# A change to a kernel

A Trainium2 kernel in raw Bass. Each change is traced through the code before it is run; then its result is given, and at the end why.

## The inputs

From the reference program:

~~~python
kernel_name = 'mk_cond_resid_d1_seqx_r2_44c137'
~~~

The reference program's inputs, by name, type and shape:

~~~text
x: float32 [8, 512, 512]
cond_64: float32 [8, 64]
L0_cond_wt: float32 [8, 512]
L0_cond_wg: float32 [8, 64]
L0_cond_w_gate: float32 [8, 512, 256]
L0_cond_w_up: float32 [8, 512, 256]
L0_cond_w_down: float32 [8, 256, 512]
L0_cond_sw_gate: float32 [512, 512]
L0_cond_sw_up: float32 [512, 512]
L0_cond_sw_down: float32 [512, 512]
~~~

## The kernel

This version passes the check below. Parts that the changes do not touch are left out, as marked.

~~~python
import concourse.bass as bass
from concourse import mybir
from contextlib import ExitStack
P = 128
T, H, NE, M, SM, G = 4096, 512, 8, 256, 512, 64
KH = H // P
KM = M // P
KS = SM // P
TOPK = 2
GT = 512
NG = T // GT
TPG = GT // P
NC = T // P
EARLY = 3
U = 4
TILES = T * TOPK // P + NE - 1
TURNS = -(-TILES // U)
LAST = TILES - (TURNS - 1) * U
SLOPE = 0.01
SG, SU, SD, FIRST_E = 0, 1, 2, 3
CHUNKS = FIRST_E + 2 * NE
GU_PART = KH * 2 * M
DN_PART = KM * H
E_SIZE = 2 * (GU_PART + DN_PART)
def gu(e):
    return FIRST_E + 2 * e
# ... lines 27 to 41 stand in the diff
LAST_E = NE - 1
PIECES = KH + KM
def split_count(n):
    return n + 1
C_ID, C_TRI, C_IOTA, C_REV, C_SCAN, C_TOK, C_W = 0, 128, 256, 384, 392, 648, 680
def moe_kernel(nc, x, xT, wtT, wgT, condT, w_gate, w_up, w_down, sw_gate, sw_up, sw_down, consts, out):
    F32, F32R, F16, BF16, I32 = (mybir.dt.float32, mybir.dt.float32r, mybir.dt.float16, mybir.dt.bfloat16,
# ... lines 49 to 53 left out
    with ctx:
        def sb(name, shape, dt=F32):
            return ctx.enter_context(nc.sbuf_tensor(name, shape, dt))
        def under(name, shape, dt):
            with nc.sbuf_tensor(name, shape, dt) as t:
# ... lines 59 to 64 left out
        AHEAD = U - 1
        X_AHEAD = U
# ... lines 67 to 70 left out
        assert U == KH
        YW = 2 * TPG
        YB = 4
        slot_rows = nc.dram_tensor("slot_rows", (TILES * P, H), F32, kind="Internal").ap()
        ht_late = under("ht_late", [P, 2, KS, GT], F32R)
        wexp = sb("wexp", [P, NE * E_SIZE // 2])
        wexp16 = wexp[:, :].bitcast(F16)
        swgu = sb("swgu", [P, 2, 2, KH, SM], F16)
        swd = sb("swd", [P, 2, KS, H], F32R)
        def gu_part(e, part):
            at = e * E_SIZE + part * GU_PART
            return wexp16[:, at:at + GU_PART]
        def dn_part(e, part):
            at = e * E_SIZE + 2 * GU_PART + part * DN_PART
            return wexp16[:, at:at + DN_PART]
        cst = sb("cst", [P, C_W])
# ... lines 87 to 90 left out
        cond_sb = sb("cond_sb", [G, NG])
        bias_sb = sb("bias_sb", [NE, NG])
        pos = sb("pos", [P, TOPK, NC], I32)
        wts = sb("wts", [P, TOPK, NC])
# ... lines 95 to 97 left out
        idx_e = sb("idx_e", [P, U], I32)
        idx_c = sb("idx_c", [P, YW, TOPK], I32)
        row_h = sb("row_h", [P, 2 * TOPK, NC], F16)
        tok_h = sb("tok_h", [P, NC], F16)
        squares = sb("squares", [P, CHUNKS + 1])
        sq_all = sb("sq_all", [P, CHUNKS + 1])
        half_exp = sb("half_exp", [P, CHUNKS + 1], I32)
        scale = sb("scale", [P, CHUNKS + 1])
        inv = sb("inv", [P, CHUNKS + 1])
        x_squares = sb("x_squares", [P, NG])
# ... lines 108 to 110 left out
        h_sq = sb("h_sq", [P, U])
        h_exp = sb("h_exp", [P, U], I32)
        h_scale = sb("h_scale", [P, U])
        h_inv = sb("h_inv", [P, U])
        y_scale = sb("y_scale", [P, U])
        X = CHUNKS
        acc = sb("acc", [P, EARLY * TPG, H])
        xa = acc[:, (EARLY - 1) * TPG:EARLY * TPG, :]
        xb = sb("xb", [P, KH * GT])
        xhl_early = xb[:, :].bitcast(F16).rearrange("p (s k t) -> p s k t", s=2, k=KH)
        xrow3 = sb("xrow3", [P, H])
        xrow = [home.bitcast(F16).rearrange("p (s h) -> p s h", s=2)
                for home in (xb[:, 0:512], xb[:, 512:1024], xrow3[:, :])]
        gs_t = sb("gs_t", [P, 1024])
        gs = gs_t[:, :].rearrange("p (b t) -> p b t", b=2)
        ge = gs_t[:, 0:512].rearrange("p (b t) -> p b t", b=2)
        hrow = gs_t[:, 512:1024].bitcast(F16).rearrange("p (b s m) -> p b s m", b=2, s=2)
        lt = gs_t[0:NE, :].rearrange("p (b t) -> p b t", b=2)
        ht_early = under("ht_early", [P, 2, KS, GT], F32R)
        htx = sb("htx", [P, 2 * KS * GT])
        xhl_late = htx[:, 0:2048].bitcast(F16).rearrange("p (s k t) -> p s k t", s=2, k=KH)
# ... lines 132 to 143 stand in the diff
        def flat(v):
            return v.rearrange("p c h -> p (c h)")
        def stage(n):
            if n < 2:
                return flat(acc[:, n * TPG:(n + 1) * TPG, :])
            spare = hot_t[:, 4096 + 2 * hw:4096 + 2 * hw + GU_PART]
            left, right = area2[:, 0:DN_PART], area2[:, DN_PART:2 * DN_PART]
            if n >= FIRST_E and n == dn((n - FIRST_E) // 2):
                return right if (n - FIRST_E) // 2 % 2 else left
            return {SD: area1[:, :], gu(0): flat(acc[:, TPG:2 * TPG, :]), gu(1): area1[:, :], gu(2): spare, gu(3): area1[:, :],
                    gu(4): spare, gu(5): flat(xa), gu(6): spare}[n]
        def measured(n):
            e = (n - FIRST_E) // 2
            if n == gu(5):
                return flat(acc[:, TPG:2 * TPG, :])
            if n == gu(7):
                return area1[:, :]
            if n == dn(5):
                return area2[:, 0:DN_PART]
            if n == dn(7):
                return area2[:, DN_PART:2 * DN_PART]
# ... lines 165 to 181 stand in the diff
        logit, prob, keep, eq = s3(0), s3(1), s3(2), s3(3)
        hot1, hot2, rank, tmp = s3(4), s3(5), s3(6), s3(7)
        cnt_ec = scr[:, 2048:2304].rearrange("p (e c) -> p e c", e=NE)
        cum_ec = scr[:, 2304:2560].rearrange("p (e c) -> p e c", e=NE)
        small = scr[:, 2560:2880].rearrange("p (n c) -> p n c", n=10)
        etmp = scr[:, 2880:2920].rearrange("p (n e) -> p n e", n=5)
        eint = scr[:, 2920:2928].bitcast(I32)
        row_i = scr[:, 2944:3072].bitcast(I32).rearrange("p (n c) -> p n c", n=2 * TOPK)
        member = sb("member", [P, NC, NE], BF16)
        tile_cmp = sb("tile_cmp", [P, TILES, NE])
        bank = [ctx.enter_context(nc.psum_tensor(f"bank{i}", [P, 512], F32)) for i in range(8)]
        ps_g, ps_u, ps_p = bank[0:2], bank[2:4], bank[4:8]
        ps_gu, ps_y = bank[0:4], bank[4:8]
        ps_lt, ps_bias, ps_log, ps_rank, ps_cnt, ps_map = bank[6:8], bank[4], bank[5], bank[7], bank[6], bank[1]
        wt_in, cst_in = sem("wt_in"), sem("cst_in")
        xt_in = sems("xt_in", NG)
        xa_in = sem("xa_in")
        x1_in = sems("x1_in", KH)
        ch_in, ms_in = sems("ch_in", CHUNKS), sems("ms_in", CHUNKS)
# ... lines 201 to 203 left out
        lt_mm, lt_ok, log_tr = sem("lt_mm"), sem("lt_ok"), sem("log_tr")
        r_step = sem("r_step")
        exp_in, exp_ok = sem("exp_in"), sem("exp_ok")
        member_ok, rank_mm, tokens_ok, route_ok = sem("member_ok"), sem("rank_mm"), sem("tokens_ok"), sem("route_ok")
        iota_ok, hots_ok = sem("iota_ok"), sem("hots_ok")
        counts_ok, rows_ok, map_mm, map_ok = sem("counts_ok"), sem("rows_ok"), sem("map_mm"), sem("map_ok")
        xsq_act, xsq_dve, xsum_ok, xall_ok, xscale_ok = sem("xsq_act"), sem("xsq_dve"), sem("xsum_ok"), sem("xall_ok"), sem("xscale_ok")
        sq_ok, all_ok, scale_ok, hi_ok, lo_ok = sem("sq_ok"), sem("all_ok"), sem("scale_ok"), sem("hi_ok"), sem("lo_ok")
# ... lines 212 to 214 left out
        p_mm, p_ok = sem("p_mm"), sem("p_ok")
# ... lines 216 to 218 left out
        xts_in, hts_in = sems("xts_in", U), sems("hts_in", U)
# ... lines 220 to 228 left out
        z_in, z_out, old_out = sems("z_in", TPG), sems("z_out", TPG), sem("old_out")
        block = ctx.enter_context(nc.Block())
        order = list(range(1, NG)) + [0]
        def chunk_loads(n, st):
# ... lines 233 to 236 left out
            if (n - FIRST_E) % 2:
                return [(st[:, 0:DN_PART].rearrange("p (k n) -> p k n", k=KM), w_down[e].rearrange("(k p) n -> p k n", p=P))]
# ... lines 239 to 241 left out
        def chunk_arrived(n):
            return 16 if n < FIRST_E or n == dn((n - FIRST_E) // 2) else 32
        def chunk_parts(n):
# ... lines 245 to 247 left out
            if n == SD:
# ... lines 249 to 257 left out
        def last_scale(n):
            c = gu(LAST_E) if n < KH else dn(LAST_E)
            return scale[:, c:c + 1]
        @block.sync
        def _(sp):
            def load_chunk(n):
                if n in BEHIND_MEASURED:
                    sp.wait_ge(sq_ok, BEHIND_MEASURED[n])
# ... lines 266 to 283 stand in the diff
                    sp.wait_ge(hi_ok, SU + 1)
                    sp.wait_ge(lo_ok, SU + 1)
                if n == gu(7):
                    sp.wait_ge(hi_ok, SD + 1)
                    sp.wait_ge(lo_ok, SD + 1)
                for dst, src in chunk_loads(n, measured(n)):
                    sp.dma_start(dst, src).then_inc(ms_in[n], 16)
            def load_x(g):
                sp.wait_ge(xhi_ok, g * KH)
                sp.wait_ge(xlo_ok, g * KH)
                sp.dma_start(xa, xT_v[:, :, g * GT:(g + 1) * GT]).then_inc(xa_in, 16)
            def load_rows(g, staged):
                sp.wait_ge(hi_ok, split_count(staged))
                sp.wait_ge(lo_ok, split_count(staged))
                sp.dma_start(acc[:, g * TPG:(g + 1) * TPG, :], x[g * GT:(g + 1) * GT, :].rearrange("(t p) h -> p t h", p=P)
                             ).then_inc(xr_in, 16)
            sp.dma_start(wt_sb[:, :, :], wtT_v).then_inc(wt_in, 16)
            for j, g in enumerate(order):
                if j == 0:
                    for k in range(KH):
                        sp.dma_start(x_router(g)[:, k * GT:(k + 1) * GT], xT_v[:, k, g * GT:(g + 1) * GT]).then_inc(x1_in[k], 16)
                else:
                    sp.dma_start(x_router(g).rearrange("p (k t) -> p k t", k=KH), xT_v[:, :, g * GT:(g + 1) * GT]
                                 ).then_inc(xt_in[g], 16)
                if j == 0:
                    sp.dma_start(wg_sb[:, :], wgT).then_inc(cst_in, 16)
                    sp.dma_start(cond_sb[:, :], condT).then_inc(cst_in, 16)
                    sp.dma_start(cst[:, :], consts).then_inc(cst_in, 16)
                if j == 1:
                    load_chunk(SG)
                if j == 3:
                    load_chunk(SU)
            load_chunk(SD)
# ... lines 317 to 323 stand in the diff
            for n in (gu(0), dn(0), gu(1), dn(1)):
                load_chunk(n)
            load_x(2)
            for n in range(gu(2), gu(LAST_E)):
                if n == gu(3):
                    load_rows(1, gu(0))
                load_chunk(n)
            load_rows(2, gu(5))
# ... lines 332 to 345 stand in the diff
                if n:
                    sp.wait_ge(last_lo_ok, n)
                if n < KH:
                    sp.dma_start(x_piece[:, 0:M], w_gate[LAST_E, n * P:(n + 1) * P, :]).then_inc(last_in, 16)
                    sp.dma_start(x_piece[:, M:2 * M], w_up[LAST_E, n * P:(n + 1) * P, :]).then_inc(last_in, 16)
                else:
                    sp.dma_start(x_piece, w_down[LAST_E, (n - KH) * P:(n - KH + 1) * P, :]).then_inc(last_in, 16)
            def load_piece(k):
                if k:
                    sp.wait_ge(xlo_ok, EARLY * KH + k)
                else:
                    sp.wait_ge(last_lo_ok, PIECES)
                sp.dma_start(x_piece, xT_v[:, k, EARLY * GT:(EARLY + 1) * GT]).then_inc(xp_in, 16)
            def turn(j, last=False):
                static = isinstance(j, int)
# ... lines 361 to 367 stand in the diff
                    if i in range(LAST_AT, X_AT, LOAD_STEP):
# ... lines 369 to 378 stand in the diff
            for i in range(TILES - AHEAD, TILES):
                store_y(i)
            def late(g, first=False, last=False, first_old=None, q0=None):
                for t in range(TPG):
                    if not first:
                        sp.wait_ge(z_out[t], g * 16 - 16 * EARLY)
                    if first and t == 0:
                        sp.wait_ge(exlo_ok, TILES)
                    if first and t == TPG // 2:
                        sp.wait_ge(ey_mm, TILES)
                    sp.dma_start(z[:, t, :], x[bass.ds((g * TPG + t) * P, P), :]).then_inc(z_in[t], 16)
                if not last:
                    sp.wait_ge(xhi_ok, g * KH + KH)
                    sp.wait_ge(xlo_ok, g * KH + KH)
                    sp.dma_start(xa_late, xT_v[:, :, bass.ds(g * GT + GT, GT)]).then_inc(xa_in, 16)
                if first_old is not None:
                    for o in range(TPG):
# ... lines 396 to 398 left out
                for t in range(TPG):
                    sp.wait_ge(p_ok, g * TPG + (t + 1))
                    sp.dma_start(out[bass.ds((g * TPG + t) * P, P), :], z[:, t, :]).then_inc(z_out[t], 16)
            late(EARLY, first=True, first_old=0, q0=0)
            for g in range(EARLY + 1, EARLY + WIDE):
                late(g, first_old=g * TPG - TPG * EARLY, q0=g * YW - YW * EARLY)
            late(NG - 2)
            late(NG - 1, last=True)
            for t in range(TPG):
                sp.wait_ge(z_out[t], 16 * (NG - EARLY))
            sp.wait_ge(old_out, 16 * EARLY * TPG)
        @block.gpsimd
        def _(pool):
            def all_sum(n):
                pool.wait_ge(sq_ok, n + 1)
# ... lines 414 to 418 left out
            def sums(a, b):
                pool.wait_ge(sq_ok, b - 1)
# ... lines 421 to 423 left out
            def gather_x(i):
                b = i % U
# ... lines 426 to 428 left out
            def turn_x(i, b):
                pool.wait_ge(exlo_ok, i + 1 - R)
                pool.wait_ge(eidx_ok, i + 1)
                index_x(i + 1, (b + 1) % U)
                gather_x(i)
            sums(FIRST_E, FIRST_SUM)
            sums(FIRST_SUM, CHUNKS)
            pool.wait_ge(map_ok, 1)
            index_x(0, 0)
            pool.wait_ge(hi_ok, split_count(gu(3)))
            pool.wait_ge(lo_ok, split_count(gu(3)))
            for b in range(R):
                if b == 2:
                    pool.wait_ge(hi_ok, split_count(dn(5)))
                    pool.wait_ge(lo_ok, split_count(dn(5)))
# ... lines 444 to 446 left out
            turn_x(R, R)
            for i in range(U, TILES - 1):
                turn_x(i, i % U)
# ... lines 450 to 468 left out
            index_y(EARLY * TPG, 0)
            for b in range(R):
                pool.wait_ge(y_out[b], 16 * len(range(b, TILES, R)))
            for g in range(EARLY, EARLY + WIDE):
                tiles = wide_order(g, (g - EARLY) * TPG)
# ... lines 474 to 476 left out
            for q in range(q0, NC - 1):
                turn_y(q, q % YW, (EARLY + WIDE) * TPG + q - q0 + 1)
            pool.wait_ge(comb_ok, NC - YB)
            pool.wait_ge(cidx_ok, NC)
            gather_y((NC - 1) % YW, (NC - 1) % YB)
        @block.scalar
        def _(act):
            A, C = nc.scalar.activation, ACT.Copy
            def square(n):
                act.wait_ge(ch_in[n], chunk_arrived(n))
                v, high, _ = chunk_parts(n)
                A(high.bitcast(BF16), v, ACT.Square, accum_out=squares[:, n:n + 1]).then_inc(sq_ok, 1)
            def measure(n):
                act.wait_ge(ms_in[n], chunk_arrived(n))
                A(measured(n), measured(n), ACT.Square, accum_out=squares[:, n:n + 1]).then_inc(sq_ok, 1)
            def high(n):
                v, hi, _ = chunk_parts(n)
                if n == SD:
                    act.wait_ge(ch_in[n], chunk_arrived(n))
                    A(hi, v, C).then_inc(hi_ok, 1)
                else:
                    if n >= FIRST_E:
                        act.wait_ge(ch_in[n], chunk_arrived(n))
                    if n == gu(4):
                        act.wait_ge(route_ok, 1)
                    if n == gu(5):
                        act.wait_ge(map_mm, 1)
                    act.wait_ge(scale_ok, n + 1 if n < FIRST_E else 3 if n < FIRST_SUM else 4)
                    A(hi, v, C, scale=scale[:, n:n + 1]).then_inc(hi_ok, 1)
            for j in range(1, NG, 2):
                act.wait_ge(xt_in[order[j]], 16)
                if j > 1:
                    act.wait_ge(xsq_act, j // 2)
                A(dump[0], x_router(order[j]), ACT.Square, accum_out=x_squares[:, j:j + 1]).then_inc(xsq_act, 1)
                if j == 1:
                    act.wait_ge(cst_in, 48)
                    A(tri[:, :], cst[:, C_TRI:C_TRI + P], C)
                    A(ones[:, :], cst[:, C_TRI:C_TRI + P], C, bias=1.0, scale=0.0).then_inc(cast, 1)
# ... lines 515 to 520 left out
            def x_high(g):
                src, dst = (xa, xhl_early) if early(g) else (xa_late, xhl_late)
                if isinstance(g, int) and g == 0:
                    act.wait_ge(xscale_ok, 1)
                    act.wait_ge(lt_mm, order.index(1) + 1)
                else:
                    act.wait_ge(xa_in, g * 16 if early(g) else g * 16 - 16)
                    act.wait_ge(gu_mm, g * KS)
                for k in range(KH):
                    A(dst[:, 0, k, :], src[:, k, :], C, scale=scale[:, X:X + 1]).then_inc(xhi_ok, 1)
            def shared_gate(s, b, first=False):
                act.wait_ge(gu_mm, s + 1)
                if not first:
                    act.wait_ge(hlo_ok, s - 1)
                A(gs[:, b, :], ps_g[b][:, :], C, scale=inv_sh[:, 0:1]).then_inc(gs_ok, 1)
            def h_high(s, m, ht):
                act.wait_ge(h_ok, s + 1)
                A(ht[:, 0, m, :], gs[:, m % 2, :], C).then_inc(hhi_ok, 1)
            def x_high_e(i):
                act.wait_ge(xg_in[i % R], 16 * (i // R + 1))
# ... lines 541 to 554 stand in the diff
                    for n in HIGH_A[s]:
                        high(n)
                    h_high(s, m, ht_early)
                    if m == KS - 1 and g + 1 < EARLY:
                        x_high(g + 1)
# ... lines 560 to 567 stand in the diff
                for n in MEASURE_DOWN[g]:
                    measure(n)
                for n in HIGH_DOWN[g]:
                    high(n)
                if g == EARLY - 1:
                    act.wait_ge(gu_mm, EARLY * KS)
                    for i in range(2):
                        x_high_e(i)
            def gate_out(i, b, first=False):
                act.wait_ge(eg_mm, i + 1)
                if not first:
                    act.wait_ge(hsq_ok, i - 1)
                A(ge[:, b % 2, :], ps_gu[b][:, 0:M], C, scale=inv_gu[:, bass.ds(i, 1)]).then_inc(eg_ok, 1)
            def h_square(i, b):
                act.wait_ge(eh_ok, i + 1)
                A(ge[:, b % 2, :], he[:, b % 2, :], ACT.Square, accum_out=h_sq[:, b:b + 1]).then_inc(hsq_ok, 1)
            def h_high_e(i, b, turned=None):
                act.wait_ge(hscale_ok, i + 1)
                if turned is not None:
                    act.wait_ge(hts_in[(b - 2) % U], turned)
                A(hrow[:, b % 2, 0, :], he[:, b % 2, :], C, scale=h_scale[:, b:b + 1]).then_inc(ehhi_ok, 1)
            def y_rows(i):
                b = i % U
# ... lines 591 to 593 left out
                A(ysb[:, i % R, :], ps_y[b][:, :], C, scale=y_scale[:, b:b + 1]).then_inc(ey_ok, 1)
            def turn(j, last=False):
                static = isinstance(j, int)
                for b in range(LAST if last else U):
                    i = j * U + b
                    gate_out(i, b, first=static and i < 2)
                    if i + X_AHEAD < TILES:
                        x_high_e(i + X_AHEAD)
# ... lines 602 to 609 left out
                    if loaded in range(LAST_AT, X_AT, LOAD_STEP):
                        n = (loaded - LAST_AT) // LOAD_STEP
                        act.wait_ge(last_in, 16 * (n + 1 + min(n + 1, KH)))
                        A(last_part(n, 0), x_piece, C, scale=last_scale(n)).then_inc(last_hi_ok, 1)
                    if loaded in range(X_AT, X_END, LOAD_STEP):
                        k = (loaded - X_AT) // LOAD_STEP
                        act.wait_ge(xp_in, 16 * (k + 1))
                        A(xhl_late[:, 0, k, :], x_piece, C, scale=scale[:, X:X + 1]).then_inc(xhi_ok, 1)
# ... lines 618 to 622 left out
            turn(TURNS - 1, last=True)
# ... lines 624 to 627 left out
            for i in (TILES - 2, TILES - 1):
                y_rows(i)
                act.wait_ge(hts_in[i % U], 16 * (i // U + 1))
# ... lines 631 to 634 left out
            for g in range(EARLY + 1, NG):
# ... lines 636 to 640 left out
        def _(dve):
# ... lines 642 to 658 left out
            def chunk_low(n):
# ... lines 660 to 663 left out
                else:
                    V.scalar_tensor_tensor(lo, v, scale[:, n:n + 1], hi, ALU.mult, ALU.subtract).then_inc(lo_ok, 1)
            def chunk_scales(a, b, sums):
                dve.wait_ge(all_ok, sums)
                c = slice(a, b)
                power(sq_all[:, c], half_exp[:, c], scale[:, c], inv[:, c]).then_inc(scale_ok, 1)
            def x_scale():
                dve.wait_ge(xsq_act, NG // 2)
                dve.wait_ge(xsq_dve, NG // 2)
# ... lines 673 to 675 left out
                V.tensor_scalar(inv_sh[:, 0:2], inv[:, SG:SU + 1], inv[:, X:X + 1], None, ALU.mult).then_inc(xscale_ok, 1)
            for j, g in enumerate(order):
                if j % 2 == 0:
                    if j:
                        dve.wait_ge(xt_in[g], 16)
                        dve.wait_ge(xsq_dve, j // 2)
# ... lines 682 to 684 left out
                    V.scalar_tensor_tensor(dump[1], x_router(g), 1.0, x_router(g), ALU.mult, ALU.mult,
                                           accum_out=x_squares[:, j:j + 1]).then_inc(xsq_dve, 1)
                if j == 0:
                    dve.wait_ge(bias_mm, 1)
                    V.tensor_copy(bias_sb[:, :], ps_bias[0:NE, 0:NG]).then_inc(bias_ok, 1)
# ... lines 690 to 692 left out
                dve.wait_ge(lt_mm, j + 1)
                if j >= 2:
                    dve.wait_ge(log_tr, j - 1)
                V.tensor_scalar(lt[:, j % 2, :], ps_lt[j % 2][0:NE, :], bias_sb[:, g:g + 1], 0.5,
                                ALU.add, ALU.mult).then_inc(lt_ok, 1)
# ... lines 698 to 704 left out
            def x_low(g):
                src, dst = (xa, xhl_early) if early(g) else (xa_late, xhl_late)
                for k in range(KH):
                    dve.wait_ge(xhi_ok, g * KH + (k + 1))
                    V.scalar_tensor_tensor(dst[:, 1, k, :], src[:, k, :], scale[:, X:X + 1], dst[:, 0, k, :],
                                           ALU.mult, ALU.subtract).then_inc(xlo_ok, 1)
            mx, den, m1, m2, r1, r2, wsum = (small[:, i] for i in range(7))
            x_low(0)
            dve.wait_ge(log_tr, NG)
# ... lines 714 to 719 left out
            then(V.tensor_tensor(prob, prob, bc(den), ALU.mult))
            rev = cst[:, C_REV:C_REV + NE].unsqueeze(1).to_broadcast([P, NC, NE])
            then(V.tensor_reduce(m1, prob, AX.X, ALU.max))
            then(V.tensor_tensor(eq, prob, bc(m1), ALU.is_equal))
            then(V.tensor_tensor(eq, eq, rev, ALU.mult))
            then(V.tensor_reduce(r1, eq, AX.X, ALU.max))
            then(V.tensor_tensor(hot1, rev, bc(r1), ALU.is_equal))
            def second_choice():
                then(V.scalar_tensor_tensor(keep, hot1, -2.0, prob, ALU.mult, ALU.add))
                then(V.tensor_reduce(m2, keep, AX.X, ALU.max))
                then(V.tensor_tensor(eq, keep, bc(m2), ALU.is_equal))
                then(V.tensor_tensor(eq, eq, rev, ALU.mult))
                then(V.tensor_reduce(r2, eq, AX.X, ALU.max))
                then(V.tensor_tensor(hot2, rev, bc(r2), ALU.is_equal))
                V.tensor_tensor(member[:, :, :], hot1, hot2, ALU.add).then_inc(member_ok, 1)
            end = etmp[:, 2]
            def weights():
# ... lines 737 to 739 left out
                V.tensor_tensor(wts[:, 0, :], m1, wsum, ALU.mult)
                V.tensor_tensor(wts[:, 1, :], m2, wsum, ALU.mult)
            def counts():
                dve.wait_ge(rank_mm, 1)
                V.tensor_copy(rank, ps_rank[:, 0:NC * NE].rearrange("p (c e) -> p c e", e=NE))
                V.tensor_copy(cnt_ec, ps_cnt[:, 0:NC * NE].rearrange("p (c e) -> p e c", e=NE)).then_inc(counts_ok, 1)
                dve.wait_ge(counts_ok, 1)
            def positions():
                cnt_f = cnt_ec.rearrange("p e c -> p (e c)")
                cum_f = cum_ec.rearrange("p e c -> p (e c)")
                then(V.tensor_tensor_scan(cum_f, cst[:, C_SCAN:C_SCAN + NE * NC], cnt_f, 0.0, ALU.mult, ALU.add))
                then(V.tensor_tensor(cnt_ec, cum_ec, cnt_ec, ALU.subtract))
                then(V.tensor_tensor(rank, rank, cnt_ec.rearrange("p e c -> p c e"), ALU.add))
            def tiles_of_experts():
                tot, tiles, _, base, one = (etmp[:, i] for i in range(5))
                then(V.tensor_scalar(tot, cum_ec[:, :, NC - 1], float(P - 1), None, ALU.add))
# ... lines 756 to 759 left out
                then(V.tensor_tensor_scan(end, one, tiles, 0.0, ALU.mult, ALU.add))
                then(V.tensor_tensor(base, end, tiles, ALU.subtract))
                then(V.tensor_scalar(base, base, float(P), None, ALU.mult))
                then(V.tensor_tensor(rank, rank, base.unsqueeze(1).to_broadcast([P, NC, NE]), ALU.add))
            def slots():
                for k, hot in enumerate((hot1, hot2)):
                    then(V.tensor_tensor(tmp, hot, rank, ALU.mult))
                    then(V.tensor_reduce(small[:, 8 + k], tmp, AX.X, ALU.add))
                then(V.tensor_copy(pos[:, :, :], small[:, 8:10, :]))
                V.tensor_scalar(row_i[:, 0:TOPK, :], pos[:, :, :], P - 1, None, ALU.bitwise_and)
                then(V.tensor_scalar(row_i[:, TOPK:2 * TOPK, :], pos[:, :, :], 7, None, ALU.logical_shift_right))
                then(V.tensor_copy(row_h[:, :, :], row_i[:, :, :]))
                tb = [P, TILES, NE]
                then(V.tensor_tensor(tile_cmp[:, :, :], end.unsqueeze(1).to_broadcast(tb),
                                     cst[:, C_IOTA:C_IOTA + TILES].unsqueeze(2).to_broadcast(tb), ALU.is_le))
# ... lines 775 to 777 left out
            def tile_hots():
                tb = [P, TILES, NE]
                then(V.tensor_tensor(tile_cmp[:, :, :], cst[:, C_IOTA:C_IOTA + NE].unsqueeze(1).to_broadcast(tb),
                                     tile_f[:, :].unsqueeze(2).to_broadcast(tb), ALU.is_equal))
            def tile_scales(down):
                tb = [P, TILES, NE]
                prod = area1[:, 1024:1024 + TILES * NE].rearrange("p (t e) -> p t e", e=NE)
                src, dst = inv[:, FIRST_E + down:CHUNKS:2], (inv_gu, inv_dn)[down]
                dve.wait_ge(scale_ok, 4)
                then(V.tensor_tensor(prod, tile_cmp[:, :, :], src.unsqueeze(1).to_broadcast(tb), ALU.mult))
# ... lines 788 to 804 stand in the diff
                g = gs[:, b, :]
                dve.wait_ge(gs_ok, s + 1)
                V.scalar_tensor_tensor(g, g, SLOPE, g, ALU.mult, ALU.max).then_inc(lg_ok, 1)
                dve.wait_ge(lg_ok, s + 1)
                V.scalar_tensor_tensor(g, ps_u[b][:, :], inv_sh[:, 1:2], g, ALU.mult, ALU.mult).then_inc(h_ok, 1)
                for n in chunks:
# ... lines 811 to 813 left out
            def add_p(rows, g, t):
                dve.wait_ge(p_mm, g * TPG + (t + 1))
                V.tensor_tensor(rows, ps_p[t][:, :], rows, ALU.add).then_inc(p_ok, 1)
            def x_low_e(i, b):
                dve.wait_ge(exhi_ok, i + 1)
                V.scalar_tensor_tensor(xrow[i % R][:, 1, :], xg[i % R], scale[:, X:X + 1], xrow[i % R][:, 0, :],
                                       ALU.mult, ALU.subtract).then_inc(exlo_ok, 1)
            def rows_out(g):
                dve.wait_ge(xr_in, 16 * (g + 1))
                for t in range(TPG):
                    add_p(acc[:, g * TPG + t, :], g, t)
            def token_slots():
                dve.wait_ge(map_mm, 1)
                V.tensor_scalar(slot_tok[:, :], ps_map[:, 0:TILES], float(T // 2), None, ALU.add).then_inc(map_ok, 1)
            for g in range(EARLY):
                for m in range(KS):
                    s = g * KS + m
                    if s == 2:
                        counts()
                    shared_h(s, m, ht_early, LOW_A[s])
                    if s == 0:
                        second_choice()
# ... lines 836 to 844 stand in the diff
                        rows_out(1)
                    if m == KS - 1 and g + 1 < EARLY:
# ... lines 847 to 870 stand in the diff
                dve.wait_ge(eg_ok, i + 1)
                V.scalar_tensor_tensor(g, g, SLOPE, g, ALU.mult, ALU.max).then_inc(elg_ok, 1)
                dve.wait_ge(elg_ok, i + 1)
                if not first:
                    dve.wait_ge(ehlo_ok, i - 1)
                V.scalar_tensor_tensor(h, ps_gu[b][:, M:2 * M], inv_gu[:, bass.ds(i, 1)], g, ALU.mult, ALU.mult
                                       ).then_inc(eh_ok, 1)
                if i + X_AHEAD < TILES:
                    x_low_e(i + X_AHEAD, b)
# ... lines 880 to 883 left out
                V.tensor_scalar(h_scale[:, c].bitcast(I32), h_exp[:, c], -TWO23, 204 * TWO23, ALU.mult, ALU.add
                                ).then_inc(hscale_ok, 1)
                V.tensor_scalar(h_inv[:, c].bitcast(I32), h_exp[:, c], TWO23, 50 * TWO23, ALU.mult, ALU.add
                                ).then_inc(hinv_ok, 1)
                dve.wait_ge(hinv_ok, i + 1)
                V.tensor_tensor(y_scale[:, c], h_inv[:, c], inv_dn[:, bass.ds(i, 1)], ALU.mult).then_inc(yscale_ok, 1)
                dve.wait_ge(hscale_ok, i + 1)
                dve.wait_ge(ehhi_ok, i + 1)
                V.scalar_tensor_tensor(hrow[:, b % 2, 1, :], h, h_scale[:, c], hrow[:, b % 2, 0, :], ALU.mult, ALU.subtract
# ... lines 893 to 895 left out
            rows_out(EARLY - 1)
            for i in range(U * (TURNS - 1)):
                b = i % U
                if i >= U:
# ... lines 900 to 902 left out
                if loaded in range(LAST_AT, X_AT, LOAD_STEP):
                    n = (loaded - LAST_AT) // LOAD_STEP
                    dve.wait_ge(last_hi_ok, n + 1)
                    V.scalar_tensor_tensor(last_part(n, 1), x_piece, last_scale(n), last_part(n, 0), ALU.mult, ALU.subtract
                                           ).then_inc(last_lo_ok, 1)
                if loaded in range(X_AT, X_END, LOAD_STEP):
                    k = (loaded - X_AT) // LOAD_STEP
                    dve.wait_ge(xhi_ok, EARLY * KH + k + 1)
                    V.scalar_tensor_tensor(xhl_late[:, 1, k, :], x_piece, scale[:, X:X + 1], xhl_late[:, 0, k, :],
                                           ALU.mult, ALU.subtract).then_inc(xlo_ok, 1)
# ... lines 913 to 916 left out
            def combine(rows, c, q, b, turns):
                dve.wait_ge(yg_in[b], turns * 32)
                V.scalar_tensor_tensor(rows, yg[:, b, 0, :], wts[:, 0, bass.ds(c, 1)], rows, ALU.mult, ALU.add
                                       ).then_inc(half_ok, 1)
                dve.wait_ge(half_ok, q + 1)
                return V.scalar_tensor_tensor(rows, yg[:, b, 1, :], wts[:, 1, bass.ds(c, 1)], rows, ALU.mult, ALU.add
                                              ).then_inc(comb_ok, 1)
            def late(g, q0, first_old=None):
                per = 2 if first_old is not None else 1
                n = 0
                for m in range(KS):
                    shared_h(g * KS + m, m, ht_late)
                    if m == KS - 1 and not (isinstance(g, int) and g == NG - 1):
                        x_low(g + 1)
                    for _ in range((0, per, per, 2 * per)[m]):
# ... lines 932 to 934 left out
                        if n % per == 0:
                            dve.wait_ge(z_in[t], g * 16 - 16 * (EARLY - 1))
                            combine(z[:, t, :], g * TPG + t, q, n % YB, turns)
# ... lines 938 to 941 left out
                for t in range(TPG):
# ... lines 943 to 945 left out
            for g in range(EARLY + 1, EARLY + WIDE):
                late(g, g * YW - YW * EARLY, first_old=g * TPG - TPG * EARLY)
            late(NG - 2, YW * WIDE)
            late(NG - 1, YW * WIDE + TPG)
        @block.tensor
        def _(pe):
            mm = nc.tensor.matmul
            ident = cst[:, C_ID:C_ID + P]
            PASSES = ((0, 0), (0, 1), (1, 0))
            pe.wait_ge(wt_in, 16)
            def logits_tr(j):
                pe.wait_ge(lt_ok, j + 1)
                for t in range(TPG):
                    c = order[j] * TPG + t
                    last = nc.tensor.transpose(ps_log[:, c * NE:(c + 1) * NE], lt[:, j % 2, t * P:(t + 1) * P],
                                               ident[0:NE, 0:NE])
                last.then_inc(log_tr, 1)
            for j, g in enumerate(order):
# ... lines 964 to 967 left out
                for k in range(KH):
                    if j == 0:
                        pe.wait_ge(x1_in[k], 16)
                    last = mm(ps_lt[j % 2][0:NE, :], wt_sb[:, k, :], x_router(g)[:, k * GT:(k + 1) * GT],
                              start=k == 0, stop=k == KH - 1)
                last.then_inc(lt_mm, 1)
                if j == 0:
                    pe.wait_ge(cst_in, 48)
                    mm(ps_bias[0:NE, 0:NG], wg_sb[:, :], cond_sb[:, :], start=True, stop=True).then_inc(bias_mm, 1)
                if j >= 1:
                    logits_tr(j - 1)
            logits_tr(NG - 1)
            def gate_up(s, m, g, first=False):
                b = m % 2
                xhl = xhl_early if early(g) else xhl_late
                if not first:
                    pe.wait_ge(h_ok, s - 1)
                for which, ps in ((0, ps_g), (1, ps_u)):
                    n = 0
                    for k in range(KH):
                        if m == 0 and which == 0:
                            pe.wait_ge(xlo_ok, g * KH + (k + 1))
                        for wp, xp in PASSES:
                            last = mm(ps[b][:, :], swgu[:, which, wp, k, m * P:(m + 1) * P], xhl[:, xp, k, :],
                                      start=n == 0, stop=n == 3 * KH - 1)
                            n += 1
                last.then_inc(gu_mm, 1)
# ... lines 995 to 1002 stand in the diff
                            pe.wait_ge(p_ok, g * TPG + (t + 1 - TPG))
                        if m == 0 and t == 2 and early(g) and g == 0:
                            pe.wait_ge(counts_ok, 1)
                        for n, (hp, wp) in enumerate(PASSES):
                            last = mm(ps_p[t][:, :], ht[:, hp, m, t * P:(t + 1) * P], swd[:, wp, m, :],
                                      start=m == 0 and n == 0, stop=m == KS - 1 and n == 2)
                        if m == KS - 1:
                            last.then_inc(p_mm, 1)
            def slot_map():
                pe.wait_ge(rows_ok, TOPK)
                pe.wait_ge(tokens_ok, TOPK)
                pe.wait_ge(h_ok, 2 * KS)
# ... lines 1015 to 1021 stand in the diff
            pe.wait_ge(lo_ok, 2)
# ... lines 1023 to 1028 stand in the diff
                    if s == 2:
                        pe.wait_ge(cast, 1)
                        pe.wait_ge(member_ok, 1)
                        mem = member[:, :, :].rearrange("p c e -> p (c e)")
                        mm(ps_rank[:, 0:NC * NE], tri[:, :], mem, start=True, stop=True)
                        mm(ps_cnt[:, 0:NC * NE], ones[:, :], mem, start=True, stop=True).then_inc(rank_mm, 1)
                if g == 0:
                    pe.wait_ge(lo_ok, SD + 1)
                down(g)
            def expert_gate_up(i, b, turned, first, e):
# ... lines 1039 to 1041 left out
                if not first:
                    pe.wait_ge(eh_ok, i - (U - 1))
                n = 0
                for wp in range(2):
                    for k in range(KH):
                        w = wexp16[:, bass.ds(e * E_SIZE + (wp * GU_PART + k * 2 * M), 2 * M)]
                        for xp in range(2 - wp):
                            last = mm(ps_gu[b][:, :], xts[b][:, xp * KH + k, :], w, start=n == 0, stop=n == 3 * KH - 1)
                            n += 1
                last.then_inc(eg_mm, 1)
            def expert_down(i, b, turned, first, e):
                pe.wait_ge(hts_in[b], turned)
                pe.wait_ge(yscale_ok, i + 1)
                if not first:
                    pe.wait_ge(ey_ok, i - (U - 1))
                n = 0
                for wp in range(2):
                    for m in range(KM):
                        w = wexp16[:, bass.ds(e * E_SIZE + (2 * GU_PART + wp * DN_PART + m * H), H)]
                        for hp in range(2 - wp):
                            last = mm(ps_y[b][:, :], hts[:, b, hp * KM + m, :], w, start=n == 0, stop=n == 3 * KM - 1)
                            n += 1
                last.then_inc(ey_mm, 1)
# ... lines 1065 to 1067 left out
            pe.wait_ge(lo_ok, gu(LAST_E))
            def turn(j, last=False):
                static = isinstance(j, int)
                for b in range(LAST if last else U):
                    i = j * U + b
                    expert_gate_up(i, b, j * 16 + 16, static and i < U, expert(i))
                    if static and i == AHEAD:
                        pe.wait_ge(p_ok, EARLY * TPG)
                    if b >= AHEAD:
                        expert_down(i - AHEAD, b - AHEAD, j * 16 + 16, static and i < U + AHEAD, expert(i - AHEAD))
                    elif not (static and i < AHEAD):
                        expert_down(i - AHEAD, b - AHEAD + U, j * 16, static and i < U + AHEAD, expert(i - AHEAD))
            for j in range(TURNS - 1):
                turn(j)
            turn(TURNS - 1, last=True)
            def last_down(i):
                expert_down(i, i % U, 16 * (i // U + 1), False, expert(i))
# ... lines 1085 to 1093 left out
            for g in range(EARLY + 1, NG):
# ... lines 1095 to 1127 left out
~~~

## The check

Each version is built for the chip and then run in the instruction-level simulator with its race detector on. The run must end, and the outputs must be finite and agree with the reference within bounds. A version can fail by a data race, a semaphore race, a deadlock, NaN or inf, wrong values, a read of memory that it has not written, or a refusal by the build. The simulator fills memory that was never written with NaN and refuses most reads of bytes that still belong to an earlier tile. The race detector takes semaphore waits and drains, with what follows from them, as order. Queue order serves between TensorE's matmuls and transposes, except in the row-tile case below; on another engine it does not order a compute instruction's write after an earlier compute instruction's read, whatever the distance. It also counts as data races, when nothing orders them, two engines on one PSUM bank and 32-partition quadrant, reads included; two matmuls from different row tiles of one tiling mode into one bank and quadrant; and two Pool instructions in which different Q7 cores both read or both write the same 16 partitions, the cores being counted from each operand's start partition. A wait on an engine's compute instruction covers its earlier compute instructions. Most reads of SBUF or PSUM bytes last written under another tensor's name are refused, padding included.

## Change 1, to the kernel above

~~~diff
--- before.py
+++ after.py
@@ -27,15 +27,15 @@
 def dn(e):
     return FIRST_E + 2 * e + 1
 FIRST_SUM = dn(5) + 1
-MEASURE_A = [[gu(0)], [], [gu(2)], [gu(3)], [], [gu(7)], [], [], [], [], [], []]
-MEASURE_B = [[dn(0)], [gu(1), dn(1)], [dn(2)], [], [dn(6)], [dn(7)], [], [], [], [], [], []]
-MEASURE_DOWN = [[dn(3), gu(4), dn(4), gu(5), dn(5)], [], []]
-HIGH_A = [[], [SD], [], [], [], [], [dn(0)], [dn(1)], [gu(4)], [], [dn(5)], [dn(6)]]
-HIGH_B = [[], [], [], [], [], [gu(0)], [gu(1)], [gu(2)], [dn(4)], [gu(5)], [gu(6)], []]
-HIGH_DOWN = [[], [dn(2), gu(3), dn(3)], []]
+MEASURE_A = [[gu(1)], [gu(2)], [gu(3)], [gu(4)], [gu(6)], [gu(7)], [], [], [], [], [], []]
+MEASURE_B = [[dn(1)], [dn(2)], [dn(3)], [dn(4)], [dn(6)], [dn(7)], [], [], [], [], [], []]
+MEASURE_DOWN = [[gu(5), dn(5)], [], []]
+HIGH_A = [[], [SD], [], [], [], [], [dn(0)], [dn(1)], [dn(3)], [dn(4)], [dn(5)], [dn(6)]]
+HIGH_B = [[], [], [], [], [], [gu(0)], [gu(1)], [gu(2)], [gu(4)], [gu(5)], [gu(6)], []]
+HIGH_DOWN = [[], [dn(2), gu(3)], []]
 LOW_A = [[], [SD], [], [], [], [], [], [], [], [], [], []]
-LOW_B = [[], [], [], [], [], [], [gu(0), dn(0)], [gu(1)], [dn(3), gu(4)], [dn(4), gu(5)], [dn(5), gu(6)], [dn(6)]]
-LOW_DOWN = [[], [dn(1), gu(2), dn(2), gu(3)], []]
+LOW_B = [[], [], [], [], [], [], [], [gu(0), dn(0)], [dn(1), gu(2)], [dn(2), gu(3), dn(3)], [gu(4), dn(4)], [gu(5), dn(5)]]
+LOW_DOWN = [[], [gu(1)], [gu(6), dn(6)]]
 BEHIND_MEASURED = {gu(0): gu(5), dn(0): dn(5), gu(1): gu(7), dn(1): dn(7)}
 BEHIND_SPLIT = {dn(2): dn(0), gu(3): gu(1), dn(3): dn(1), gu(4): gu(2), dn(4): dn(2), dn(5): dn(3), gu(6): gu(4),
                 dn(6): dn(4)}
@@ -132,12 +132,12 @@
         xa_late = htx[:, 2048:4096].rearrange("p (k t) -> p k t", k=KH)
         he = htx[:, 2048:2560].rearrange("p (b m) -> p b m", b=2)
         x_piece = htx[:, 2560:3072]
-        xts = [home.bitcast(F16).rearrange("p (k t) -> p k t", k=2 * KH)
-               for home in (xb[:, 1024:1536], xb[:, 1536:2048], htx[:, 3072:3584], htx[:, 3584:4096])]
         area1 = sb("area1", [P, 2048])
         area2 = sb("area2", [P, 2048])
         xg = [area1[:, 0:512], area1[:, 512:1024], area2[:, 1536:2048]]
-        hts = area1[:, 1024:2048].bitcast(F16).rearrange("p (b k t) -> p b k t", b=U, k=2 * KM)
+        xts = [home.bitcast(F16).rearrange("p (k t) -> p k t", k=2 * KH)
+               for home in (xb[:, 1024:1536], xb[:, 1536:2048], area1[:, 1024:1536], area1[:, 1536:2048])]
+        hts = htx[:, 3072:4096].bitcast(F16).rearrange("p (b k t) -> p b k t", b=U, k=2 * KM)
         z = area1[:, :].rearrange("p (b h) -> p b h", b=TPG)
         ysb = area2[:, 0:R * H].rearrange("p (b h) -> p b h", b=R)
         yg = wexp[:, 4096:4096 + YB * TOPK * H].rearrange("p (b k h) -> p b k h", b=YB, k=TOPK)
@@ -165,17 +165,17 @@
             at = (e % 3) * (E_SIZE // 2)
             return hot_t[:, at + GU_PART:at + GU_PART + DN_PART] if n == dn(e) else hot_t[:, at:at + GU_PART]
         def x_router(g):
-            at = 5 * E_SIZE // 2 + (g - 4) * KH * GT
+            at = (g - 4) * KH * GT
             return (flat(xa), xb[:, :], htx[:, 0:2048], htx[:, 2048:4096])[g] if g < 4 else wexp[:, at:at + KH * GT]
         def early(g):
             return isinstance(g, int) and g < EARLY
         scr = wexp[:, 4 * E_SIZE // 2:5 * E_SIZE // 2]
         hot_t = wexp[:, 5 * E_SIZE // 2:]
-        hot_row = hot_t[:, 0:4096].bitcast(F16).rearrange("p (k r c) -> p k r c", k=TOPK, c=NC)
+        hot_row = hot_t[:, 0:4096].bitcast(F16).rearrange("p (k c r j) -> p k c r j", k=TOPK, c=NC // 2, j=2)
         hw = TILES * NC // 2
-        hot_v = [hot_t[:, 4096 + k * hw:4096 + (k + 1) * hw].bitcast(F16).rearrange("p (t c) -> p t c", c=NC)
+        hot_v = [hot_t[:, 4096 + k * hw:4096 + (k + 1) * hw].bitcast(F16).rearrange("p (c t j) -> p c t j", c=NC // 2, j=2)
                  for k in range(TOPK)]
-        iota_t = hot_t[:, 4096 + 2 * hw:4096 + 2 * hw + GU_PART].bitcast(F16).rearrange("p (r c) -> p r c", c=NC)
+        iota_t = sb("iota_t", [P, P, 2], F16)[:, :, :]
         dump = [scr[:, k * 1024:(k + 1) * 1024].bitcast(BF16) for k in range(2)]
         def s3(i):
             return scr[:, i * 256:(i + 1) * 256].rearrange("p (c e) -> p c e", e=NE)
@@ -266,18 +266,12 @@
                 if n in BEHIND_SPLIT:
                     sp.wait_ge(hi_ok, split_count(BEHIND_SPLIT[n]))
                     sp.wait_ge(lo_ok, split_count(BEHIND_SPLIT[n]))
-                if n == gu(2):
-                    sp.wait_ge(rows_ok, TOPK)
                 if n == gu(5):
                     sp.wait_ge(xhi_ok, EARLY * KH)
                     sp.wait_ge(xlo_ok, EARLY * KH)
                 for dst, src in chunk_loads(n, stage(n)):
                     sp.dma_start(dst, src).then_inc(ch_in[n], 16)
             def load_to_measure(n):
-                if n == gu(0):
-                    sp.wait_ge(lt_mm, NG)
-                    sp.wait_ge(xsq_act, NG // 2)
-                    sp.wait_ge(xsq_dve, NG // 2)
                 if n in (gu(3), gu(4), gu(6)):
                     sp.wait_ge(sq_ok, n - 5)
                 if n == gu(5):
@@ -317,7 +311,7 @@
             for e in range(NE):
                 load_to_measure(gu(e))
                 load_to_measure(dn(e))
-                if e == 0:
+                if e == 1:
                     load_rows(0, SG)
                 if e == 2:
                     load_x(1)
@@ -332,14 +326,14 @@
             def store_y(i):
                 sp.wait_ge(ey_ok, i + 1)
                 sp.dma_start(slot_rows[i * P:(i + 1) * P, :], ysb[:, i % R, :]).then_inc(y_out[i % R], 16)
-            def turn_x(i, b, first):
+            def turn_x(i, b):
                 sp.wait_ge(exlo_ok, i + 1)
-                if first and b >= 2:
-                    sp.wait_ge(p_mm, EARLY * TPG)
                 sp.sem_inc(x_go, 1)
                 sp.dma_start_transpose(xts[b], xrow[i % R].rearrange("p s h -> p (s h)")).then_inc(xts_in[b], 16)
             def turn_h(i, b):
                 sp.wait_ge(ehlo_ok, i + 1)
+                if i == 0:
+                    sp.wait_ge(p_mm, EARLY * TPG)
                 sp.sem_inc(h_go, 1)
                 sp.dma_start_transpose(hts[:, b, :, :], hrow[:, b % 2, :, :].rearrange("p s m -> p (s m)")).then_inc(hts_in[b], 16)
             def load_last(n):
@@ -361,7 +355,7 @@
                 for b in range(LAST if last else U):
                     i = j * U + b
                     if i + X_AHEAD < TILES:
-                        turn_x(i + X_AHEAD, b, False)
+                        turn_x(i + X_AHEAD, b)
                     turn_h(i, b)
                     if not (static and i < AHEAD):
                         store_y(i - AHEAD)
@@ -369,10 +363,10 @@
                         load_last((i - LAST_AT) // LOAD_STEP)
                     if i in range(X_AT, X_END, LOAD_STEP):
                         load_piece((i - X_AT) // LOAD_STEP)
-            turn_x(0, 0, True)
-            turn_x(1, 1, True)
-            turn_x(2, 2, True)
-            turn_x(3, 3, True)
+            turn_x(0, 0)
+            turn_x(1, 1)
+            turn_x(2, 2)
+            turn_x(3, 3)
             for j in range(TURNS - 1):
                 turn(j)
             turn(TURNS - 1, last=True)
@@ -541,14 +535,14 @@
                 if i >= R:
                     act.wait_ge(xts_in[(i - R) % U], 16 * ((i - R) // U + 1))
                 A(xrow[i % R][:, 0, :], xg[i % R], C, scale=scale[:, X:X + 1]).then_inc(exhi_ok, 1)
+            measure(gu(0))
             x_high(0)
+            measure(dn(0))
             act.wait_ge(exp_in, 1)
             A(prob, keep, ACT.Exp).then_inc(exp_ok, 1)
             for g in range(EARLY):
                 for m in range(KS):
                     s = g * KS + m
-                    if s == KS:
-                        measure(gu(6))
                     shared_gate(s, m % 2, first=s < 2)
                     for n in MEASURE_A[s]:
                         measure(n)
@@ -560,8 +554,7 @@
                     for n in MEASURE_B[s]:
                         measure(n)
                     if s == 2:
-                        act.wait_ge(sq_ok, dn(2))
-                        A(iota_t, cst[:, C_IOTA:C_IOTA + P].unsqueeze(2).to_broadcast([P, P, NC]), C)
+                        A(iota_t, cst[:, C_IOTA:C_IOTA + P].unsqueeze(2).to_broadcast([P, P, 2]), C)
                         A(tok_h[:, :], cst[:, C_TOK:C_TOK + NC], C).then_inc(iota_ok, 1)
                     for n in HIGH_B[s]:
                         high(n)
@@ -788,17 +781,20 @@
                 then(V.tensor_reduce(dst[:, :], prod, AX.X, ALU.add))
                 if not down:
                     V.tensor_scalar(inv_gu[:, :], inv_gu[:, :], inv[:, X:X + 1], None, ALU.mult).then_inc(tiles_ok, 1)
+            def pairs(v, shape):
+                return v.rearrange("p (c j) -> p c j", j=2).unsqueeze(2).to_broadcast(shape)
             def hot_tiles(k):
-                tb = [P, TILES, NC]
+                tb = [P, NC // 2, TILES, 2]
                 dve.wait_ge(sq_ok, dn(4))
                 dve.wait_ge(iota_ok, 1)
-                V.tensor_tensor(hot_v[k], iota_t[:, 0:TILES, :], row_h[:, TOPK + k, :].unsqueeze(1).to_broadcast(tb), ALU.is_equal
+                V.tensor_tensor(hot_v[k], iota_t[:, 0:TILES, :].unsqueeze(1).to_broadcast(tb), pairs(row_h[:, TOPK + k, :], tb), ALU.is_equal
                                 ).then_inc(hots_ok, 1)
                 dve.wait_ge(hots_ok, k + 1)
-                V.tensor_tensor(hot_v[k], hot_v[k], tok_h[:, :].unsqueeze(1).to_broadcast(tb), ALU.mult).then_inc(tokens_ok, 1)
+                V.tensor_tensor(hot_v[k], hot_v[k], pairs(tok_h[:, :], tb), ALU.mult).then_inc(tokens_ok, 1)
             def hot_rows(k):
                 dve.wait_ge(sq_ok, dn(6))
-                V.tensor_tensor(hot_row[:, k], iota_t, row_h[:, k, :].unsqueeze(1).to_broadcast([P, P, NC]), ALU.is_equal
+                tb = [P, NC // 2, P, 2]
+                V.tensor_tensor(hot_row[:, k], iota_t.unsqueeze(1).to_broadcast(tb), pairs(row_h[:, k, :], tb), ALU.is_equal
                                 ).then_inc(rows_ok, 1)
             def shared_h(s, m, ht, chunks=()):
                 b = m % 2
@@ -836,9 +832,12 @@
                     if s == 1:
                         weights()
                     if s == KS:
+                        rows_out(0)
+                    if s == KS + 1:
                         hot_tiles(0)
-                    if s == KS + 1:
+                    if s == KS + 2:
                         hot_tiles(1)
+                    if s == KS + 3:
                         hot_rows(0)
                         hot_rows(1)
                     if s == 2 * KS:
@@ -847,24 +846,25 @@
                         x_low(g + 1)
                     for n in LOW_B[s]:
                         chunk_low(n)
+                    if s == 2 * KS + 2:
+                        tile_hots()
+                    if s == 2 * KS + 3:
+                        tile_scales(1)
+                        tile_scales(0)
                 if g == 0:
                     positions()
                     tiles_of_experts()
                     slots()
                     chunk_scales(FIRST_E, FIRST_SUM, 3)
-                    rows_out(0)
+                if g == 1:
+                    token_slots()
                 if g == EARLY - 1:
                     for i in range(2):
                         x_low_e(i, i)
                 for n in LOW_DOWN[g]:
                     chunk_low(n)
-                    if n == dn(1):
-                        token_slots()
-                        chunk_scales(FIRST_SUM, CHUNKS, 4)
                 if g == 1:
-                    tile_hots()
-                    tile_scales(1)
-                    tile_scales(0)
+                    chunk_scales(FIRST_SUM, CHUNKS, 4)
             dve.wait_ge(tiles_ok, 1)
             def expert_h(i, b, first):
                 g, h = ge[:, b % 2, :], he[:, b % 2, :]
@@ -995,8 +995,6 @@
             def down(g):
                 ht = ht_early if early(g) else ht_late
                 for m in range(KS):
-                    if m == KS - 1 and early(g) and g == 1:
-                        slot_map()
                     pe.wait_ge(hlo_ok, g * KS + (m + 1))
                     for t in range(TPG):
                         if m == 0 and not (early(g) and g == 0):
@@ -1015,7 +1013,7 @@
                 n = 0
                 for k in range(TOPK):
                     for c in range(NC):
-                        last = mm(ps_map[:, 0:TILES], hot_row[:, k, :, c], hot_v[k][:, :, c],
+                        last = mm(ps_map[:, 0:TILES], hot_row[:, k, c // 2, :, c % 2], hot_v[k][:, c // 2, :, c % 2],
                                   start=n == 0, stop=n == TOPK * NC - 1)
                         n += 1
                 last.then_inc(map_mm, 1)
@@ -1023,6 +1021,8 @@
             for g in range(EARLY):
                 for m in range(KS):
                     s = g * KS + m
+                    if s == 2 * KS:
+                        slot_map()
                     if s == 2 * KS + 1:
                         pe.wait_ge(map_ok, 1)
                     gate_up(s, m, g, first=s < 2)
~~~

### Trace

1. The hunks, in order.
- Tables: MEASURE_*, HIGH_*, LOW_* redistributed over s = 0..11. BEHIND_SPLIT and BEHIND_MEASURED unchanged.
- Views: xts[2], xts[3] move from htx[3072:4096] to area1[1024:2048]; hts takes the htx range.
- x_router for g >= 4 moves to wexp words 0..8192; hot_row and hot_v become (c, ., j) layouts; iota_t becomes its own F16 tensor of 512 bytes.
- SP loads: the rows_ok wait of gu(2) and three waits of gu(0) go; load_rows(0) moves to e == 1; the p_mm wait moves from turn_x to turn_h(0).
- ACT: measure(gu(0)), measure(dn(0)) around x_high(0); iota write without its sq_ok wait; measure(gu(6)) goes into a table.
- DVE: pairs operands, rows_out(0) at s = 4, hot_tiles at 5 and 6, hot_rows at 7, token_slots after g = 1, tile_hots and tile_scales at s = 10 and 11.
- PE: slot_map moves from inside down(1) to s = 8, with new slices.

2. Numbers. gu(e) = 3 + 2e, dn(e) = 4 + 2e. GU_PART = 2048, DN_PART = 1024, E_SIZE/2 = 3072 words. TILES = 71, hw = 1136, spare = hot_t 6368..8416.

3. Do the measures stay in index order, as sq_ok needs? Order: gu0, dn0, (s0) gu1, dn1, (s1) gu2, dn2, (s2) gu3, dn3, (s3) gu4, dn4, end of g = 0 gu5, dn5, (s4) gu6, dn6, (s5) gu7, dn7. In order. SD is not among them, so after chunk n >= 3 sq_ok equals n, which suits `BEHIND_MEASURED = {gu(0): gu(5), ...}`.

4. x_router and the dropped gu(0) waits. The 8192 words now lie in experts 0..2; the measurement slots lie in hot_t, from word 15360, except those of gu(5) in acc, gu(7) in area1, and dn(5) and dn(7) in area2. Nothing shared remains for the dropped waits to protect. The first high there is gu(0) at s = 5, after ACT's `xscale_ok` wait (DVE squares) and gu_mm waits, which come behind the router matmuls on PE. Closed.

5. iota_t and spare. Spare no longer holds iota, so gu(2) needs only dn(2) measured; its load follows a wait for sq_ok dn(7). hot_v occupies hot_t 4096..6368, ending where spare begins. hot_row is 2·16·128·2 = 8192 F16 values, 4096 words. The operands of hot_tiles are [P,16,71,2], three free dims, within the three-dimensional patterns the Trainium skill gives for the two-tensor layout.

6. Space grows by 512 bytes. The big tensors make 198 KiB and many small ones are in left-out lines, so the total cannot be formed.

7. slot_map at s = 8. ps_map is bank 1. `pe.wait_ge(h_ok, 2 * KS)` means all eight h are out, so ps_g[1] has been read; gate_up(8) uses banks 0 and 2, and gate_up(9) waits for map_ok. token_slots comes after s = 7 on DVE and needs map_mm, which needs rows_ok from s = 7 and down(1); down(1) needs p_ok 4 from rows_out(0) at s = 4. No cycle there.

8. xts and hts homes. turn_x(2) waits for exlo_ok 3, which DVE issues after tile_scales has used area1[1024:1592]. turn_h(0) waits for p_mm 12 before writing over ht_early. Late z[2] and xa_late follow `sp.wait_ge(ey_mm, TILES)`. Ordered.

9. Splits: do HIGH and LOW run in chunk order? High: SD (s1), B5 gu0, A6 dn0, B6 gu1, A7 dn1, B7 gu2, end of g = 1 dn2, gu3, A8 dn3, B8 gu4, A9 dn4, B9 gu5, A10 dn5, B10 gu6, A11 dn6. Low: SD (s1), B7 gu0, dn0, end of g = 1 gu1, B8 dn1, gu2, B9 dn2, gu3, dn3, B10 gu4, dn4, B11 gu5, dn5, end of g = 2 gu6, dn6. Both in order, so split_count(n) = n + 1 means what it should.

10. Can every load come in time for its high? Take the end of g = 1. high(dn2) needs the dn(2) load, behind dn(0): lo_ok 5, given at B7. high(gu3) needs gu(3), behind gu(1): lo_ok 6, given after token_slots. DVE reaches that without ACT's next step, so ACT passes. At that point lo_ok = 6: SG, SU, SD, gu0, dn0, gu1.

11. Now s = 8. ACT runs shared_gate(8), then
`for n in HIGH_A[s]: high(n)` and only then `h_high(s, m, ht_early)`.
HIGH_A[8] is [dn(3)]. In high, `act.wait_ge(ch_in[n], chunk_arrived(n))` blocks until the dn(3) load lands. SP's load_chunk(dn(3)) has `sp.wait_ge(lo_ok, split_count(BEHIND_SPLIT[n]))` with dn(3): dn(1), so lo_ok >= 7. The seventh low is chunk_low(dn(1)).

12. Where does DVE issue chunk_low(dn(1))? Only in LOW_B[8], which the loop reaches after `shared_h(s, m, ht_early, LOW_A[s])`. Can shared_h(8) end without ACT's h_high(8)? Its tail, lines 811 to 813, is left out. The printed parts fix its role: h_high fills `ht[:, 0, m, :]` with hhi_ok, down waits for `hlo_ok, g * KS + (m + 1)` and multiplies ht[:, 1], and no printed DVE line of the early loop outside shared_h gives that hlo_ok. The low half is gs minus the high half, so it must follow hhi_ok 9.

13. The cycle: DVE in shared_h(8) needs hhi_ok 9; ACT's h_high(8) stands behind high(dn3); that needs ch_in[dn(3)]; SP holds that load for lo_ok 7; that low stands behind shared_h(8) on DVE. ACT issues in order, and the Trainium skill states ScalarE and VectorE queues as strict FIFO, so nothing overtakes.

14. Could an earlier low supply the seventh count? LOW_DOWN[1] holds only gu(1), and LOW_A only SD; the base had dn(1) and gu(2) in LOW_DOWN[1], ahead of s = 8. The same shape recurs at s = 9, where HIGH_A has dn(4), behind dn(2), which is low only in LOW_B[9]. At s = 10, dn(5) behind dn(3) is satisfied by LOW_B[9], so the trouble is confined to these two.

15. Weighing. The moved buffers and dropped waits traced are ordered, and no race was found ahead of s = 8. The wait cycle at s = 8 holds on every schedule, the only unprinted link being the hhi_ok wait within shared_h, which the data flow requires. The forecast is a run that stops with ACT, DVE and SP waiting on each other, PE and Pool behind them.

Verdict before the run: it deadlocks (chance of passing: 4 in 100).

### Result

The version deadlocked.

~~~text
DeadlockException: Deadlock detected!
simulate(): machine quiescent with 41 timeline(s) still parked — deadlock:
  core 0 I-134: parked on SemWait { wait: SyncWait { sync_type: semaphore, id: 182, ant_name: Some("lo_ok"), wait_mode: sem_ge_imm, wait_value: Some(7), wait_reg: None }, receive_overhead_ns: 0 }
  core 0 I-1740: parked on SemWait { wait: SyncWait { sync_type: semaphore, id: 125, ant_name: Some("ch_in10"), wait_mode: sem_ge_imm, wait_value: Some(16), wait_reg: None }, receive_overhead_ns: 4 }
  core 0 I-3192: parked on SemWait { wait: SyncWait { sync_type: semaphore, id: 189, ant_name: Some("hhi_ok"), wait_mode: sem_ge_imm, wait_value: Some(9), wait_reg: None }, receive_overhead_ns: 7 }
  core 0 I-5480: parked on SemWait { wait: SyncWait { sync_type: semaphore, id: 188, ant_name: Some("h_ok"), wait_mode: sem_ge_imm, wait_value: Some(10), wait_reg: None }, receive_overhead_ns: 29 }
[cut]
~~~

## Trying a fix

Steps 11 to 14 found this: I-1740 is `high(dn(3))` on `ch_in10`, I-134 the load on `lo_ok` 7, I-3192 the DVE on `hhi_ok` 9, I-5480 PE on `h_ok` 10. The rest is cut. Both early entries, `dn(3)` and `dn(4)`, must follow their step's `h_high`.

~~~diff
--- before.py
+++ after.py
@@ -31,6 +31,6 @@
 MEASURE_B = [[dn(1)], [dn(2)], [dn(3)], [dn(4)], [dn(6)], [dn(7)], [], [], [], [], [], []]
 MEASURE_DOWN = [[gu(5), dn(5)], [], []]
-HIGH_A = [[], [SD], [], [], [], [], [dn(0)], [dn(1)], [dn(3)], [dn(4)], [dn(5)], [dn(6)]]
-HIGH_B = [[], [], [], [], [], [gu(0)], [gu(1)], [gu(2)], [gu(4)], [gu(5)], [gu(6)], []]
+HIGH_A = [[], [SD], [], [], [], [], [dn(0)], [dn(1)], [], [], [dn(5)], [dn(6)]]
+HIGH_B = [[], [], [], [], [], [gu(0)], [gu(1)], [gu(2)], [dn(3), gu(4)], [dn(4), gu(5)], [gu(6)], []]
 HIGH_DOWN = [[], [dn(2), gu(3)], []]
 LOW_A = [[], [SD], [], [], [], [], [], [], [], [], [], []]
~~~

`h_high(8)` now releases `shared_h(8)`, whose `LOW_B[8]` frees the loads of `dn(3)` and `gu(4)`; `LOW_B[9]` likewise frees `dn(4)`, and later `dn(5)`. `LOW_B[10]` frees `gu(6)` and `dn(6)`. The high order stays by index, so every count keeps its meaning, and no space is added. The risk is a race that the deadlock hid, in the moved `xts` and `hts` homes or in `tile_scales`; the printed waits seem to order these, so a pass is likely. Chance of passing: 85 in 100.

The patched version passed the check.

The run confirms that the patch cures the cycle at s = 8, and no fault showed behind it; the patched version was not run on a chip. The entry for `dn(4)` was not tested alone. "must follow their step's `h_high`" is too strong: by the printed waits, `dn(1)` in `LOW_DOWN[1]` would also free the load of `dn(3)` (not run). Given up is the place of two highs ahead of `h_high`; they now stand before the next `shared_gate`.

## Why change 1 failed

A high that waits for a load may stand ahead of an engine's next step only if the low half that frees the load's stage can be reached without that step. This comes from the code's own waits and from in-order engine queues, which the Trainium skill calls strict FIFO for ScalarE and VectorE. Before the change, `LOW_DOWN[1]` held dn(1) and dn(2), so the stages of both later loads were freed ahead of s = 8. A chip would hang too (not run): the skill lists unsatisfiable semaphore waits as a cause of hangs.

The trace in hindsight. Steps 11 to 14 decided it, and they hold. Step 12 inferred the hhi_ok wait inside shared_h from left-out lines; I-3192 settles it. Step 8 took the overlap of ht_early with htx from a helper partly left out, and no result bears on that directly. Step 14's second fault, dn(4) in HIGH_A[9] behind dn(2) in LOW_B[9], was not reached in the failing run; the patched version removes it by moving dn(4) to HIGH_B[9]. The moved views, slot_map and the dropped waits, closed in steps 4 to 8, stand in the patched version, which passed the check.

To carry over. When a schedule table moves work between in-order engines, find for each split the load it waits for and the earlier low half that frees that load's stage, and check that this low half is not queued behind something the waiting engine issues only afterwards.
